# A change to a kernel

A Trainium2 kernel in raw Bass. Each change is traced through the code before it is run; then its result is given, and at the end why.

## The inputs

The reference program's inputs, by name, type and shape:

~~~text
x: float32 [4, 1024, 256]
ctx_1024: float32 [4, 77, 256]
L0_attn_Wq: float32 [256, 256]
L0_attn_Wk: float32 [256, 256]
L0_attn_Wv: float32 [256, 256]
L0_attn_Wb: float32 [256, 4]
L0_attn_conv_q_w: float32 [256, 4]
L0_attn_conv_k_w: float32 [256, 4]
L0_attn_conv_v_w: float32 [256, 4]
L0_attn_local_w: float32 [256, 7]
L0_attn_mid_w: float32 [256, 25]
L0_attn_r_w1: float32 [312, 624]
L0_attn_r_b1: float32 [624]
L0_attn_r_w2: float32 [624, 16]
L0_attn_r_b2: float32 [16]
L0_attn_mix_w: float32 [4, 64]
L0_attn_onorm_w: float32 [64]
L0_attn_Wo: float32 [256, 256]
L0_xattn_wq: float32 [256, 256]
L0_xattn_wk: float32 [256, 256]
L0_xattn_wv: float32 [256, 256]
L0_xattn_wo: float32 [256, 256]
L0_xattn_rel_bias: float32 [32, 16]
L0_ffn_w1: float32 [1024, 256]
L0_ffn_b1: float32 [1024]
L0_ffn_w2: float32 [256, 1024]
L0_ffn_b2: float32 [256]
L1_attn_k: float32 [2048, 256]
L1_attn_v: float32 [2048, 256]
L1_xattn_g_norm: float32 [256]
L1_xattn_null_kv: float32 [2, 64]
L1_xattn_Wq: float32 [256, 1024]
L1_xattn_Wkv: float32 [256, 2048]
L1_xattn_q_scale: float32 [64]
L1_xattn_k_scale: float32 [64]
L1_xattn_Wout: float32 [1024, 256]
L1_xattn_g_out: float32 [256]
L1_ffn_signatures_raw: float32 [64, 256]
L1_ffn_knot_values: float32 [8]
L1_ffn_temperature: float32 [1]
L1_ffn_compress_w1: float32 [256, 64]
L1_ffn_compress_b1: float32 [64]
L1_ffn_compress_w2: float32 [64, 2]
L1_ffn_compress_b2: float32 [2]
L1_ffn_spline_w1: float32 [64, 2, 16]
L1_ffn_spline_b1: float32 [64, 16]
L1_ffn_spline_w2: float32 [64, 16, 1]
L1_ffn_spline_b2: float32 [64, 1]
L1_ffn_directions: float32 [64, 256]
L1_ffn_norm_gamma: float32 [256]
L1_ffn_norm_beta: float32 [256]
L1_ffn_output_scale: float32 [1]
~~~

## The kernel

This version passes the check below. Parts that the changes do not touch are left out, as marked.

~~~python
from contextlib import ExitStack
import numpy as np
import concourse.bass as bass
from concourse import mybir
F32 = mybir.dt.float32
BF16 = mybir.dt.bfloat16
I32 = mybir.dt.int32
ALU = mybir.AluOpType
ACT = mybir.ActivationFunctionType
X = mybir.AxisListType.X
P = 128
NB = 4
# ... lines 13 to 16 left out
G = NB * P
# ... lines 18 to 21 left out
KL = 7
KM = 25
HV = KM - 1
PT = 12
# ... lines 26 to 81 left out
def decoder(nc, A, out, upto):
    ctx = ExitStack()
    with ctx:
# ... lines 85 to 141 left out
        S = sb("S", [P, NB, 2, P])
# ... lines 143 to 150 left out
        pool_step, act_step, dve_step = sem("pool_step"), sem("act_step"), sem("dve_step")
# ... lines 152 to 206 left out
        with s1:
# ... lines 208 to 240 left out
            with nc.Block() as block:
                @block.sync
                def _(sp):
                    for dst, src, done in all_loads[0::2]:
                        sp.dma_start(dst, src, allow_slow_non_contiguous=True).then_inc(done, 16)
# ... lines 246 to 293 left out
                def _(act):
                    for dst, src, done in all_loads[1::2]:
                        act.dma_start(dst, src, allow_slow_non_contiguous=True).then_inc(done, 16)
# ... lines 297 to 408 left out
        def norm_stats(dve, do, src, stats=True):
# ... lines 410 to 421 left out
        def layer_norm(dve, do, dst, src, signal=None, stats=True):
# ... lines 423 to 456 left out
        def delta_attention(t):
            st = ExitStack()
            with st:
# ... lines 460 to 577 left out
                branch = sb("branch", [P, 2, ND, G], F32, sQ)
# ... lines 579 to 583 left out
                with sC:
                    gp, m1, t0, up, uc, pp, pc, xp, xc = (lsem(n) for n in (
                        "kk_made", "pair_blocks", "T_start", "T_turned", "U_copied", "P_made", "P_copied", "X_made", "T_grown"))
                    jobs = [(w, c, k, kk, wt) for w, kk, k0, wt in ((0, KL, 0, localw), (1, KM, PT, midw)) for k in range(k0, kk) for c in range(ND)]
                    taps_p, prod_r = lsem("taps_added"), lsem("tap_products")
                    prod = sb("prod", [P, ND, G], F32, sC)
                    early = xb[:, :, :].rearrange("p (c k) d -> p c (k d)", c=ND)
                    def tap(eng, dst, c, k, kk, wt, first):
                        a = dst.rearrange("p (b l) -> p b l", b=NB)
                        v = vh[:, c, :, HV - (kk - 1) + k:HV - (kk - 1) + k + P]
                        if first:
                            return eng.tensor_scalar(a, v, wt[:, c, k:k + 1], None, ALU.mult)
                        return eng.scalar_tensor_tensor(a, v, wt[:, c, k:k + 1], a, ALU.mult, ALU.add)
                    slots = len(LEVELS) * NB * 2
                    def grown(m, s):
                        return m.rearrange("p h (n two s) -> p h n two s", two=2, s=s)[:, :, :, 0, :]
                    with nc.Block() as block:
                        @block.tensor
                        def _(pe):
                            for b in range(NB):
                                for h in range(H):
                                    r = slice((h % 2) * DH, (h % 2 + 1) * DH)
                                    m = pe.matmul(PS[:, 2 * b + h % 2, (h // 2) * P:(h // 2 + 1) * P], kq[r, b, h // 2, 0:P], kq[r, b, h // 2, 0:P], start=True, stop=True)
                                m.then_inc(gp, 1)
                            def turn_T(b, n):
                                pe.wait_ge(xc if n else t0, (n - 1) * NB + b + 1 if n else b + 1)
                                for h in range(H):
                                    m = pe.transpose(PS[:, 2 * b + 1, h * P:(h + 1) * P], T[b][:, h, :], ident[:, :])
                                m.then_inc(up, 1)
                            def products(b, n, s):
                                for h in range(H):
                                    m = pe.matmul(PS[:, 2 * b, h * 64:(h + 1) * 64].rearrange("p (h n s) -> p h n s", h=1, s=s), KU[:, b, h, :],
                                                  grown(T[b][:, h:h + 1, :], s), start=True, stop=True)
                                m.then_inc(pp, 1)
                            def corrections(b, n):
                                pe.wait_ge(pc, n * NB + b + 1)
                                pe.wait_ge(uc, n * NB + b + 1)
                                for h in range(H):
                                    m = pe.matmul(PS[:, 2 * b, 256 + h * 64:256 + (h + 1) * 64], U[:, b, h, :], W[b][:, h, :], start=True, stop=True)
                                m.then_inc(xp, 1)
                            first, second = range(0, NB // 2), range(NB // 2, NB)
                            for b in first:
                                turn_T(b, 0)
                            for n, s in enumerate(LEVELS):
                                for b in first:
                                    products(b, n, s)
                                for b in second:
                                    turn_T(b, n)
                                for b in first:
                                    corrections(b, n)
                                for b in second:
                                    products(b, n, s)
                                for b in first:
                                    turn_T(b, n + 1)
                                for b in second:
                                    corrections(b, n)
                            for b in second:
                                turn_T(b, len(LEVELS))
                        @block.scalar
                        def _(act):
                            do = Steps(act, act_step, counts)
                            def product(k):
                                for c in range(ND):
                                    if k > 1:
                                        act.wait_ge(taps_p, ND * (k - 2) + c + 1)
                                    dst = (prod if k else early)[:, c, :].rearrange("p (b l) -> p b l", b=NB)
                                    do(act.activation(dst, vh[:, c, :, HV - (KM - 1) + k:HV - (KM - 1) + k + P], ACT.Copy, scale=midw[:, c, k:k + 1]), prod_r, lag=1)
                            for n in range(len(LEVELS) + 1):
                                for b in range(NB):
                                    act.wait_ge(up, n * NB + b + 1)
                                    do(act.activation(U[:, b, :, :].rearrange("p h n -> p (h n)"), PS[:, 2 * b + 1, :], ACT.Copy), uc)
                                    k = (n * NB + b) // 2
                                    if b % 2 and k < PT:
                                        product(k)
                        @block.gpsimd
                        def _(pool):
                            do = Steps(pool, pool_step, counts)
                            for b in range(NB):
                                pool.wait_ge(m1, b + 1)
                                do(pool.tensor_tensor(T[b], T[b], bc(nbeta[:, b, :], P), ALU.mult))
                                do(pool.tensor_tensor(T[b], T[b], rows(ident[:, :], H), ALU.add), t0)
                            for k in range(PT):
                                for c in range(ND):
                                    pool.wait_ge(prod_r, ND * k + c + 1)
                                    if k:
                                        do(pool.tensor_tensor(early[:, c, :], early[:, c, :], prod[:, c, :], ALU.add), taps_p, lag=1)
                        @block.vector
                        def _(dve):
                            do = Steps(dve, dve_step, counts)
                            done = [0, 0]
                            def conv():
                                done[0] += 1
                                while done[1] * slots < len(jobs) * done[0]:
                                    w, c, k, kk, wt = jobs[done[1]]
                                    do(tap(dve, branch[:, w, c, :], c, k, kk, wt, k == (PT if w else 0)), lag=1)
                                    done[1] += 1
                            for b in range(NB):
                                dve.wait_ge(gp, b + 1)
                                for dst, mask, sig in ((KU[:, b, :, :], maskU, None), (T[b], mask1, m1)):
                                    for k in range(2):
                                        kk = PS[:, 2 * b + k, 0:2 * P].rearrange("p (a n) -> p a n", a=2)
                                        do(dve.tensor_tensor(dst[:, k:H:2, :], kk, rows(mask[:, :], 2), ALU.mult), sig if k else None, lag=3)
                            for n, s in enumerate(LEVELS):
                                for pair in (range(0, NB // 2), range(NB // 2, NB)):
# ... lines 688 to 700 stand in the diff
                sD = ExitStack()
                with sD:
                    R = xb
                    u = O4[:, :, 2, :]
                    aT = KU
                    kqm, am = lsem("kq_made"), lsem("kq_masked")
                    ks, rd, um, ucp, om, ocp, sp_, bt = (lsem(n) for n in ("kS_made", "r_ready", "u_made", "u_copied", "o_made", "o_copied", "S_made", "branch_turned"))
                    with nc.Block() as block:
                        @block.tensor
                        def _(pe):
                            for b in range(NB):
                                for h in range(H):
                                    r = slice((h % 2) * DH, (h % 2 + 1) * DH)
                                    m = pe.matmul(PS[:, 2 * b + h % 2, (h // 2) * P:(h // 2 + 1) * P], kq[r, b, h // 2, 0:P], kq[r, b, h // 2, P:2 * P], start=True, stop=True)
                                m.then_inc(kqm, 1)
                            for b in range(NB):
                                pe.wait_ge(am, b + 1)
                                for pr in range(2):
                                    m = pe.matmul(PS[:, 2 * b, pr * P:(pr + 1) * P], kq[:, b, pr, 0:P], S[:, b, pr, :], start=True, stop=True)
                                m.then_inc(ks, 1)
                            for b in range(NB):
                                pe.wait_ge(rd, b + 1)
                                for h in range(H):
                                    m = pe.matmul(PS[:, 2 * b, 256 + h * DH:256 + (h + 1) * DH], U[:, b, h, :], R[:, b, h * DH:(h + 1) * DH], start=True, stop=True)
                                m.then_inc(um, 1)
                            for b in range(NB):
                                pe.wait_ge(ucp, b + 1)
                                for pr in range(2):
                                    pe.matmul(PS[:, 2 * b + 1, pr * P:(pr + 1) * P], kq[:, b, pr, P:2 * P], S[:, b, pr, :], start=True, stop=False, skip_group_check=True)
                                    for h in (2 * pr, 2 * pr + 1):
                                        m = pe.matmul(PS[:, 2 * b + 1, h * DH:(h + 1) * DH], aT[:, b, h, :], u[:, b, h * DH:(h + 1) * DH], start=False, stop=h % 2 == 1, skip_group_check=True)
                                m.then_inc(om, 1)
                                for pr in range(2):
                                    m = pe.matmul(PS[:, 2 * b + 1, 256 + pr * P:256 + (pr + 1) * P], kt[:, b, pr * P:(pr + 1) * P], u[:, b, pr * P:(pr + 1) * P], start=True, stop=True)
                                m.then_inc(sp_, 1)
                            for b in range(NB):
                                for w in range(2):
                                    for c in range(ND):
                                        m = pe.transpose(PS[:, 2 * b, (w * ND + c) * P:(w * ND + c + 1) * P], branch[:, w, c, b * P:(b + 1) * P], ident[:, :])
                                m.then_inc(bt, 1)
                        @block.scalar
                        def _(act):
                            do = Steps(act, act_step, counts)
                            for b in range(NB):
                                act.wait_ge(um, b + 1)
                                do(act.activation(u[:, b, :], PS[:, 2 * b, 256:512], ACT.Copy), ucp, lag=1)
                            for b in range(NB):
                                act.wait_ge(sp_, b + 1)
                                do(act.activation(O4[:, b, 2, :], PS[:, 2 * b + 1, 0:256], ACT.Copy), ocp, lag=1)
                            for b in range(NB):
                                act.wait_ge(bt, b + 1)
                                do(act.activation(O4[:, b, 0:2, :].rearrange("p w n -> p (w n)"), PS[:, 2 * b, :], ACT.Copy), lag=1)
                        @block.vector
                        def _(dve):
                            do = Steps(dve, dve_step, counts)
                            for b in range(NB):
                                dve.wait_ge(kqm, b + 1)
                                for k in range(2):
                                    do(dve.tensor_tensor(aT[:, b, k:H:2, :], PS[:, 2 * b + k, 0:2 * P].rearrange("p (a n) -> p a n", a=2), rows(maskI[:, :], 2), ALU.mult),
                                       am if k else None, lag=3)
                            for b in range(NB):
                                dve.wait_ge(ks, b + 1)
                                do(dve.tensor_tensor(R[:, b, :], O4[:, b, 3, :], PS[:, 2 * b, 0:D], ALU.subtract))
                                v = R[:, b, :].rearrange("p (h d) -> p h d", h=H)
                                do(dve.tensor_tensor(v, v, bc(beta[:, b, :], DH), ALU.mult), rd)
                            for b in range(NB):
                                dve.wait_ge(ocp, b + 1)
                                for k in range(2):
                                    r = slice(k * DH, (k + 1) * DH)
                                    dS = PS[r, 2 * b + 1, 256:512].rearrange("p (a n) -> p a n", a=2)[:, :, k * DH:(k + 1) * DH]
                                    do(dve.tensor_tensor(S[r, b, :, k * DH:(k + 1) * DH], S[r, b, :, k * DH:(k + 1) * DH], dS, ALU.add), lag=3)
                sQ.close()
                fT = tb("fT", [NF * H, G])
                sE = ExitStack()
                with sE:
                    sqs = sb("sqs", [P, NOUT * H, DH], F32, sE)
                    crs = sb("crs", [P, 2, 6, D], F32, sE)
                    sm = sb("sm", [P, NB, NOUT * H], F32, sE)
                    s2_ = sb("s2_", [P, NB, NOUT * H], F32, sE)
                    F = sb("F", [P, NB, NF, H], F32, sE)
# ... lines 781 to 1584 left out
~~~

## The check

Each version is built for the chip and then run in the instruction-level simulator with its race detector on. The run must end, and the outputs must be finite and agree with the reference within bounds. A version can fail by a data race, a semaphore race, a deadlock, NaN or inf, wrong values, a read of memory that it has not written, or a refusal by the build. The simulator fills memory that was never written with NaN and refuses most reads of bytes that still belong to an earlier tile. The race detector takes semaphore waits and drains, with what follows from them, as order. Queue order serves between TensorE's matmuls and transposes, except in the row-tile case below; on another engine it does not order a compute instruction's write after an earlier compute instruction's read, whatever the distance. It also counts as data races, when nothing orders them, two engines on one PSUM bank and 32-partition quadrant, reads included; two matmuls from different row tiles of one tiling mode into one bank and quadrant; and two Pool instructions in which different Q7 cores both read or both write the same 16 partitions, the cores being counted from each operand's start partition. A wait on an engine's compute instruction covers its earlier compute instructions. Most reads of SBUF or PSUM bytes last written under another tensor's name are refused, padding included.

## Change 1, to the kernel above

~~~diff
--- before.py
+++ after.py
@@ -688,13 +688,15 @@
                                     for b in pair:
                                         dve.wait_ge(pp, n * NB + b + 1)
                                         do(dve.tensor_tensor(W[b], PS[:, 2 * b, 0:256].rearrange("p (h n) -> p h n", h=H), bc(nbeta[:, b, :], 64), ALU.mult), pc)
-                                        conv()
+                                    conv()
+                                    conv()
                                     for b in pair:
                                         dve.wait_ge(xp, n * NB + b + 1)
                                         e = grown(T[b], s)
                                         mask = rows(pairs[:, n, :], H).rearrange("p h (n s) -> p h n s", s=s)
                                         do(dve.copy_predicated(e, mask, PS[:, 2 * b, 256:512].rearrange("p (h n s) -> p h n s", h=H, s=s)), xc)
-                                        conv()
+                                    conv()
+                                    conv()
                             dve.wait_ge(taps_p, ND * (PT - 1))
                             do(dve.tensor_tensor(branch[:, 1, :, :], branch[:, 1, :, :], early, ALU.add))
                             do(dve.tensor_copy(vh[:, :, :, 0:HV], vh[:, :, :, P:P + HV]))
~~~

### Trace

1. The diff, in order.
- First hunk half: `conv()` leaves the `W` loop. Two calls follow each pair's loop. It touches `branch`, reads `vh`, and moves taps relative to `W`, banks 2b and `pc`.
- Second half: `conv()` leaves the `copy_predicated` loop. Two calls follow it. It touches the taps relative to `T`, banks 2b and `xc`. No shape, buffer or semaphore is new.

2. Number of calls. Before, each level made 2 pairs x (2+2) = 8 calls. After, each pair makes 2+2 = 4, so 8 again, which is `NB * 2`. `slots = len(LEVELS) * NB * 2` is still reached. ND is 2, because `(w * ND + c + 1) * P` must fill a 512-column bank. The jobs number (7 + 13) x 2 = 40. On the last call `done[0] == slots`, so the loop leaves no job behind. No tap is lost or repeated.

3. Can the two engines block each other? PE at level n runs products for b = 0,1, turns 2,3, corrections 0,1, products 2,3, turns 0,1, corrections 2,3. DVE waits `pp` 4n+1, 4n+2, then `xp` 4n+1, 4n+2, then the same for 3 and 4. At n=0 these are 1,2 / 1,2 / 3,4 / 3,4. Its `pc` increments still precede its `xp` waits, and taps wait on no other engine. ACT and Pool exchange `prod_r` and `taps_p`; ACT's last product stands behind its wait for `up` 24, which needs `xc` 20, and DVE issues that before it waits for `taps_p`. No cycle arises.

4. PSUM banks. `W[b]` reads bank 2b after `pp`; corrections write it after `pc`; `copy_predicated` reads it after `xp`; the next `turn_T` waits on `xc`. Taps touch SBUF only. These orders close the bank question at the first, middle and last level.

5. Adjacent taps. Does tap (c, k+1) read an unfinished tap (c, k)? Jobs alternate c = 0, 1. `do(tap(...), lag=1)` receives an instruction already issued, so the natural reading is that the queue then waits until all but the latest one step have finished. Tap c=0,k is followed by c=1,k; after that one's `do`, c=0,k is complete before c=0,k+1 starts. The in-place accumulation is ordered, even with two taps back to back.

6. What follows the last tap? The definition of `Steps` is left out. Its use fits step 5: `do(dve.tensor_tensor(R[:, b, :], ...))` without a lag is followed by an in-place multiply of the same bytes, and a lag appears where the next instruction is independent. Where does job 39 (w=1, c=1, k=24) fall? It issues when `39 * slots < 40 * done[0]`. `LEVELS` is left out; `mask1` makes the first pair blocks and P is 128, which suggests s = 2..64, six levels and 48 slots. Then done[0] > 46.8, so call 47. With seven levels and 56 slots it is > 54.6, call 55. In both it is the last but one call.

7. Before the change, call 47 stood after `copy_predicated` for b=2. Then came `copy_predicated` for b=3 with `do(..., xc)` and no lag, which waited for everything, tap 39 included. Call 48 issued nothing. That lag-free step was what completed the last tap.

8. After the change, calls 45 and 46 follow the last pair's `W` loop; job 38 (c=0) issues at call 46, since 38 x 1.2 = 45.6. Calls 47 and 48 both follow the final `copy_predicated`. Call 47 issues job 39 writing `branch[:, 1, 1, :]` with `lag=1`, leaving it outstanding. Call 48 issues nothing.

9. Next is `dve.wait_ge(taps_p, ND * (PT - 1))`, a count of 22. Does it cover the tap? Pool increments it after waits on `prod_r`, which ACT increments; neither waits for a DVE tap. The following `tensor_tensor(branch[:, 1, :, :], branch[:, 1, :, :], early, ALU.add)` reads and rewrites the bytes tap 39 is writing. The Trainium skill on VectorE says the DRAIN between operations does not make a same-engine read-after-write safe; a semaphore is needed. None stands here. The add's own `do` waits only afterwards.

10. Remaining place: `tensor_copy` on `vh` overwrites columns the taps read. The add's lag-free `do` stands before it and covers tap 39, so that write is ordered.

11. Weighing. Counts, banks and waits across engines hold. The one fault is the final tap followed by the dependent add on DVE, present on every schedule under the natural reading of `lag`. The reservation is the unseen `Steps`. The forecast is a data race on `branch[:, 1, 1, :]`.

Verdict before the run: it fails with a data race (chance of passing: 13 in 100).

### Result

The version failed with a data race.

~~~text
RaceCondition: Single-core race (core 0)
READ(branch) without proper synchronization with prior op WRITE(branch) which is DVE instruction #231, but this READ is only synchronized with DVE instructions through #230.
Prior Instruction I-1768 : DVE TensorScalarPtr wait:S[T_grown]>=24 out=[dt.float32@branch_set+1536:[[2048, 128], [1, 512]]] in=[dt.float32@vh_set+632:[[1216, 128], [152, 4], [1, 128]], dt.float32@midw_set+49:[[50, 128], [1, 1]], dt.float32@branch_set+1536:[[2048, 128], [1, 512]]] op0=AluOpType.mult reverse0=False op1=AluOpType.add reverse1=False apply_transpose=False is_tensor_scalar_addr=False is_scalar_tensor_tensor=True is_tensor_tensor_scan=False negate_second_output=False  update:S[dve_step]++1
Current Instruction I-1771 : DVE TensorTensor wait:S[taps_added]>=22 out=[dt.float32@branch_set+1024:[[2048, 128], [1, 1024]]] in=[dt.float32@branch_set+1024:[[2048, 128], [1, 1024]], dt.float32@xb_set:[[1024, 128], [1, 1024]]] op=AluOpType.add  update:S[dve_step]++1
~~~

## Trying a fix

Steps 8 and 9 found this: DVE #231, I-1768, is tap 39, issued with `lag=1` after `T_grown` 24. The add I-1771 waits only for `taps_added` 22 and DVE through #230. The last tap needs a lag-free `do`, placed in `conv()` so that it holds wherever the calls stand.

~~~diff
--- before.py
+++ after.py
@@ -676,5 +676,9 @@
                                 while done[1] * slots < len(jobs) * done[0]:
                                     w, c, k, kk, wt = jobs[done[1]]
-                                    do(tap(dve, branch[:, w, c, :], c, k, kk, wt, k == (PT if w else 0)), lag=1)
+                                    made = tap(dve, branch[:, w, c, :], c, k, kk, wt, k == (PT if w else 0))
+                                    if done[1] == len(jobs) - 1:
+                                        do(made)
+                                    else:
+                                        do(made, lag=1)
                                     done[1] += 1
                             for b in range(NB):
~~~

The lag-free `do` on job 39 makes DVE wait for that tap before the add, as the lag-free `copy_predicated` once did. All other taps keep their lag, and no semaphore or count between engines is added. The wait depends only on DVE work already issued, so it cannot form a cycle. The later `vh` copy follows the lag-free add. What remains is the unseen `Steps` and a possible hidden second fault. Chance of passing: 95 in 100.

The patched version passed the check.

The pass confirms that a full wait after job 39 closes the race and that no second fault was hidden; the patched version was not run on a chip. The patch cures the fault and keeps the batched `conv()` calls. It gives up only letting DVE run on past the last tap. A wait directly before the add would serve too. `Steps` is left out, so the meaning of a lag-free `do` was inferred, and the pass bears it out.

## Why change 1 failed

A read on VectorE of bytes that an earlier VectorE instruction writes needs a wait or a drain that covers the write; issue order is not enough. The rule comes from the check, and the Trainium skill's VectorE page agrees. Before the change the lag-free `do(..., xc)` for b=3 protected the add. Harm on a chip is unclear: the stale reads measured there were immediate, while this add reads 512 elements of c=0 before the tap's bytes.

The trace in hindsight. The forecast was right. Steps 7 to 9 decided it, and they hold: job 39 falls at call 47 of 48, after the last lag-free `do`, and the wait for 22 (2 x 11) counts Pool additions.

Recounted: 40 jobs, 39 x 48 / 40 = 46.8, and 38 x 48 / 40 = 45.6, hence call 46.

Steps 5 and 6 rested on the left-out `Steps`, and step 6 guessed `LEVELS`. The failing run fits both. Tap 39 itself carries the wait for `T_grown` 24, the lag-free wait on the `copy_predicated` just before it, and the add has no order past #230, so `lag=1` did not wait for the newest instruction. `T_grown` at 24 gives six levels of four blocks. Step 10, that the add's `do` covers the tap before the `vh` copy, was not tested alone: in the patched version the tap is already waited for.

To carry over. When work issued with a nonzero lag is moved past the last fully waited instruction of its engine, find which call issues its final item. Then check that a wait or a drain covers that item before any later instruction reads or overwrites its output.
